# A change to a kernel

A Trainium2 kernel in raw Bass. Each change is traced through the code before it is run; then its result is given, and at the end why.

## The inputs

The reference program's inputs, by name, type and shape:

~~~text
x: float32 [2, 1024, 256]
ctx_1024: float32 [2, 154, 256]
mask_1x1xSxS2_bk1: bool [1, 1, 1024, 154]
L0_xattn_Wq: float32 [256, 1024]
L0_xattn_bq: float32 [1024]
L0_xattn_Wk: float32 [256, 1024]
L0_xattn_bk: float32 [1024]
L0_xattn_Wv: float32 [256, 1024]
L0_xattn_bv: float32 [1024]
L0_xattn_Wo: float32 [1024, 256]
L0_xattn_bo: float32 [256]
L0_ffn_norm_g: float32 [256]
L0_ffn_norm_b: float32 [256]
L0_ffn_slot_g: float32 [256]
L0_ffn_slot_b: float32 [256]
L0_ffn_scale: float32 [1]
L0_ffn_slot_embeds: float32 [16, 64, 256]
L0_ffn_Wg: float32 [16, 256, 512]
L0_ffn_bg: float32 [16, 512]
L0_ffn_Wu: float32 [16, 256, 512]
L0_ffn_bu: float32 [16, 512]
L0_ffn_Wd: float32 [16, 512, 256]
L0_ffn_bd: float32 [16, 256]
~~~

## The kernel

This version passes the check below. Parts that the changes do not touch are left out, as marked.

~~~python
from contextlib import ExitStack
import concourse.bass as bass
from concourse import mybir
P = 128
F32 = mybir.dt.float32
F32R = mybir.dt.float32r
BF16 = mybir.dt.bfloat16
U8 = mybir.dt.uint8
ALU = mybir.AluOpType
ACT = mybir.ActivationFunctionType
AX = mybir.AxisListType.X
EPS = 1e-5
# ... lines 13 to 25 stand in the diff
N2_AT = 20
A_LATE = 2
# ... lines 28 to 35 left out
def attention_schedule(groups, quads):
    steps = groups * quads
    order = []
    for n in range(steps + 2):
        g, q = divmod(n, quads)
        now, nxt, last, before = n < steps, n + 1 < steps, 1 <= n <= steps, n >= 2
        norm, result = q == 1 and g + 1 < groups, q == 1 and g >= 1
        parts = {"Q0": [("Q", n + 1, 0)] * nxt, "Q1": [("Q", n + 1, 1)] * nxt,
                 "S00": [("S", n, 0, 0)] * now, "S01": [("S", n, 0, 1)] * now,
                 "S10": [("S", n, 1, 0)] * now, "S11": [("S", n, 1, 1)] * now,
                 "R0": [("R", n, 0)] * now, "R1": [("R", n - 1, 1)] * last,
                 "T0": [("T", n - 1, 0)] * last, "T1": [("T", n - 1, 1)] * last, "T2": [("T", n - 1, 2)] * last,
                 "PV0": [("PV", n - 2, 0)] * before, "PV1": [("PV", n - 2, 1)] * before,
                 "LN": [("LN", g + 1)] * norm, "XN": [("XN", g + 1)] * norm,
                 "Y0": [("Y", g - 1, 0)] * result, "Y1": [("Y", g - 1, 1)] * result,
                 "xT0": [("xT", g + 1, 0)] * (q == quads - 2 and g + 1 < groups and now),
                 "xT1": [("xT", g + 1, 1)] * (q == quads - 2 and g + 1 < groups and now)}
        for part in STEP.split():
            order += parts[part]
    return order
def later(order, by):
    at = [i + by.get(ev, by.get(ev[0], 0)) for i, ev in enumerate(order)]
    return [order[i] for i in sorted(range(len(order)), key=lambda i: (at[i], i))]
def program(nc, io):
    x, ctx, mask = io["x"], io["ctx_1024"], io["mask_1x1xSxS2_bk1"]
    Wq, bq, Wk, bk = (io["L0_xattn_" + n] for n in ("Wq", "bq", "Wk", "bk"))
    Wv, bv, Wo, bo = (io["L0_xattn_" + n] for n in ("Wv", "bv", "Wo", "bo"))
    norm_g, norm_b, slot_g, slot_b = (io["L0_ffn_" + n] for n in ("norm_g", "norm_b", "slot_g", "slot_b"))
    scale, slot_embeds = io["L0_ffn_scale"], io["L0_ffn_slot_embeds"]
    Wg, bg, Wu, bu, Wd, bd = (io["L0_ffn_" + n] for n in ("Wg", "bg", "Wu", "bu", "Wd", "bd"))
    out, logits_dram = io["out"], io["logits"]
    B, N, D = x.shape
    SK = ctx.shape[1]
    DM = Wq.shape[1]
    DH = 64
    E, SLOTS, _ = slot_embeds.shape
    F = Wg.shape[2]
    KD = D // P
    TILES = B * N // P
    TB = N // P
    GROUPS = TILES // 2
    PAIRS = DM // P
    QUADS = PAIRS // 2
    TAIL = SK - P
    PK = 2 * SK
    T4 = 4 * TAIL
    ES = E * SLOTS
    ST = ES // P
# ... lines 84 to 93 stand in the diff
        at = (t + 1) * len(tail) // ST
        tail.insert(min(at + t, len(tail)), ("seT", t))
    head = attention[:last_q + 1]
    norms = [("SA",)] + [("SB", t) for t in range(ST)]
    for k, ev in enumerate(norms):
        head.insert(head.index(("S", GROUPS // B * QUADS + 1 + k, 0, 0)), ev)
    tail = tail[:N2_AT] + [("N2", 0), ("N2", 1), ("N2", 2)] + tail[N2_AT:] + [("x2T", 0)]
# ... lines 101 to 106 stand in the diff
        logits += [("A", i)] * (i < TILES - A_LATE)
        logits += {TB: [("MX", 0, 0)], TB + 2: [("MB", 0, 0), ("MX", 0, 1)], TB + 4: [("MB", 0, 1)],
                   TB + 5: [("E", 0)], TB + 6: [("E", 1)], TB + 7: [("E", 2)]}.get(i, [])
# ... lines 110 to 131 left out
    acc_no, t_no, s_no, high_no, v_no, tail_no = {}, {}, {}, {}, {}, {}
    for ev in prologue + attention + logits + slots + experts + combine:
        if ev[0] in ("cT", "K", "V", "xT", "Q", "PV", "Y", "seT", "x2T", "MX", "MB", "D", "sT", "HT", "EO", "CO"):
# ... lines 135 to 143 left out
        if ev[0] in ("cT", "K", "xT", "Q", "PV", "seT", "x2T", "sT", "HT"):
            high_no[ev] = len(high_no)
    top = ExitStack()
    top.enter_context(nc.allow_non_contiguous_dma(reason="three bias vectors, one value a partition"))
    def sb(stack, name, shape, dt=F32):
# ... lines 149 to 154 stand in the diff
    ident16 = sb(top, "ident16", [P, P], BF16)
    ones = sb(top, "ones", [P, P])
    x1 = sb(top, "x1", [P, TILES, D])
# ... lines 158 to 161 left out
    mv2 = sb(top, "mv2", [P, TILES, 2])
    rstd2 = sb(top, "rstd2", [P, TILES])
# ... lines 164 to 170 stand in the diff
    def small(name, half, at, shape, dt=F32):
        return nc.alloc_sbuf_tensor_at(name, shape, dt, offset=room + 4 * (half * PAIRS * PK + at))
    bo_b = sb(att, "bo_b", [P, D])
    bq_c = sb(att, "bq_c", [P, PAIRS])
# ... lines 175 to 181 stand in the diff
    vt = halves(att, "vt", [T4, B, QUADS, 4 * DH])
    xn = sb(att, "xn", [P, 2, D])
# ... lines 184 to 191 left out
    xT = halves(att, "xT", [P, KD, 2 * P])
    qT = halves(att, "qT", [P, 2, 2, 2 * P])
    expo = sb(att, "expo", [P, 2, 2, 2, 2, SK])
# ... lines 195 to 201 stand in the diff
    cT = halves(pro, "cT", [P, KD, B, SK])
    cT4 = halves(pro, "cT4", [P, KD, B, 4, TAIL])
    v_f = sb(pro, "v_f", [T4, 2, 4 * DH])
    quad_mask = sb(pro, "quad_mask", [T4, 4, DH])
# ... lines 206 to 227 left out
    at = (ST + 1) * D
# ... lines 229 to 242 left out
    BW = 2 * F + D
# ... lines 244 to 247 left out
    hT = halves(ex, "hT", [P, 2, FT, P])
    lraw = sb(ex, "lraw", [P, 3, ES])
# ... lines 250 to 257 stand in the diff
    cb.close()
    ffn.close()
    assert NS + NT + NA == 8 and NA <= 4
# ... lines 261 to 270 stand in the diff
    d_lld = [sem(f"d_lld{i}") for i in range(3)]
    d_out = [sem(f"d_out{i}") for i in range(2)]
# ... lines 273 to 280 stand in the diff
    recip_ready, norm_ready = sem("recip_ready"), sem("norm_ready")
    t_full, t_high, t_free = sem("t_full"), sem("t_high"), sem("t_free")
    mv2_ready, rstd2_ready = sem("mv2_ready"), sem("rstd2_ready")
    dve_step, pool_step = sem("dve_step"), sem("pool_step")
    se_var, se_rstd, se_ready = sem("se_var"), sem("se_rstd"), sem("se_ready")
    x2_centered, x2_ready, x2_high, x2_low = sem("x2_centered"), sem("x2_ready"), sem("x2_high"), sem("x2_low")
    l_full, l_ready, amax_ready, colmax_ready = sem("l_full"), sem("l_ready"), sem("amax_ready"), sem("colmax_ready")
    diag_ready = sem("diag_ready")
    d_shift, d_exp, d_high, d_low = (sem(s) for s in ("d_shift", "d_exp", "d_high", "d_low"))
    w_high, first_low, gate_low, up_low, down_low, b_high, b_low = (sem(s) for s in (
        "w_high", "first_low", "gate_low", "up_low", "down_low", "b_high", "b_low"))
    gu_full, gate_ready, hid_ready = sem("gu_full"), sem("gate_ready"), sem("hid_ready")
    c_ready, ct_full, ct_high, ct_low, out_ready = (sem(s) for s in (
# ... lines 294 to 296 left out
    def wait_used(eng, ev):
        eng.wait_ge(acc_free, acc_no[ev] + 1)
    def wait_done(eng, ev):
        eng.wait_ge(acc_full, acc_no[ev] + 1)
    def low_made(e, w):
        if w == 0:
            return (first_low, e + 1) if e < 2 else (gate_low, e - 1)
        return (up_low if w == 1 else down_low), e + 1
# ... lines 305 to 351 stand in the diff
        sp.dma_start(sb_b[:], slot_b.unsqueeze(0).to_broadcast([P, D])).then_inc(d_se, 16)
        sp.dma_start(sc_b[:], scale.unsqueeze(0).to_broadcast([P, 1])).then_inc(d_se, 16)
        l_t = logits_dram.rearrange("(t p) s -> p t s", p=P)
        for i in range(TILES):
            sp.wait_ge(l_ready, i + 1)
            sp.dma_start(l_t[:, i], lsb[:, i]).then_inc(d_lst, 16)
        sp.wait_ge(d_shift, ST)
        sp.wait_ge(colmax_ready, TB)
        sp.wait_ge(amax_ready, TB)
        sp.wait_ge(d_lst, 16 * TILES)
        for bias, at in ((bg, 0), (bu, F), (bd, 2 * F)):
            sp.dma_start(b_raw[:, at:at + bias.shape[1]], bias).then_inc(d_bias, 16)
        for i, (e, w) in enumerate(pieces):
            if i >= RAW:
                sp.wait_ge(w_high, i - RAW + 1)
                e0, w0 = pieces[i - RAW]
                sp.wait_ge(*low_made(e0, w0))
# ... lines 369 to 372 left out
        sp.wait_ge(acc_free, SLOTS_END)
        for i in range(TILES + STORE_LAG):
            if i < TILES:
                if i >= 3:
                    sp.wait_ge(ct_full, 2 * (i - 2))
                sp.dma_start(lraw[:, i % 3], l_t[:, i]).then_inc(d_lld[i % 3], 16)
            if i >= STORE_LAG:
                o = i - STORE_LAG
                sp.wait_ge(out_ready, o + 1)
                sp.dma_start(out_t[:, o], outb[:, o % 2]).then_inc(d_out[o % 2], 16)
        for s in d_out:
            sp.wait_ge(s, 16 * TILES // 2)
    @block.gpsimd
    def _(pool):
        steps = [0]
        def link(ins):
            steps[0] += 1
            ins.then_inc(pool_step, 1)
            pool.wait_ge(pool_step, steps[0])
        link(pool.memset(ident[:], 0.0))
# ... lines 393 to 426 stand in the diff
            elif ev[0] == "R":
                _, n, pp = ev
# ... lines 429 to 476 left out
        for ev in prologue + attention + later(logits + slots, LATER_SLOTS_POOL):
            step(ev)
        wait_used(pool, ("D", B * ST - 1))
        for e, w in pieces:
# ... lines 481 to 484 left out
            high, low = weight_piece(e, w)
            pool.tensor_tensor(low, w_raw[:, i % RAW].rearrange("p (k n) -> p k n", k=KD if w == 0 else FT), high,
                               ALU.subtract).then_inc(gate_low if w == 0 else down_low, 1)
    @block.scalar
    def _(act):
# ... lines 490 to 505 stand in the diff
            if e >= 2:
# ... lines 507 to 522 stand in the diff
                ins.then_inc(acc_high, 1)
            elif ev[0] == "V":
                _, b, c, t = ev
                if t == 0:
                    wait_done(act, ev)
# ... lines 528 to 534 stand in the diff
            elif ev[0] == "Q":
# ... lines 536 to 542 stand in the diff
                s = s_no[ev]
                act.wait_ge(s_min, s + 1)
# ... lines 545 to 549 left out
            elif ev[0] == "T":
                _, n, t = ev
# ... lines 552 to 558 stand in the diff
                act.copy(pT[0][0:rows, n % 2, 2 * t:2 * t + tiles],
                         ps[0:rows, NS + k % NT, 0:tiles * 2 * P].rearrange("p (t n) -> p t n", t=tiles))\
                    .then_inc(t_high, 1)
# ... lines 562 to 567 stand in the diff
                high_half(ev, seT[0][:, :, t * P:(t + 1) * P], acc(no)[:, 0:2 * P].rearrange("p (k s) -> p k s", k=KD))
            elif ev[0] == "x2T":
                i = ev[1]
                high_half(ev, x2T[0][:, i % 2], acc(no)[:, 0:2 * P].rearrange("p (k s) -> p k s", k=KD))
                if i == 0:
                    act.wait_ge(acc_free, ATT_END)
# ... lines 574 to 583 left out
            elif ev[0] == "H":
# ... lines 585 to 587 left out
                elif n == 0:
                    act.wait_ge(x2_low, TILES)
# ... lines 590 to 619 left out
            elif ev[0] == "CT":
                _, i, c = ev
# ... lines 622 to 631 left out
        for ev in prologue + attention_act + later(logits + slots, LATER_SLOTS_ACT):
# ... lines 633 to 642 left out
        for ev in later(experts, LATER_EXPERTS_ACT) + combine:
            step(ev)
    @block.vector
    def _(dve):
        steps = [0]
        def link(ins):
            steps[0] += 1
            ins.then_inc(dve_step, 1)
            dve.wait_ge(dve_step, steps[0])
        def low_half(ev, dst, src, high, bias=None):
            dve.wait_ge(acc_high, high_no[ev] + 1)
            if bias is None:
                dve.tensor_tensor(dst, src, high, ALU.subtract).then_inc(acc_free, 1)
            else:
                dve.scalar_tensor_tensor(out=dst, in0=src, scalar=bias, in1=high, op0=ALU.add, op1=ALU.subtract)\
                    .then_inc(acc_free, 1)
        dve.memset(eps[:], EPS)
        dve.memset(mhalf[:], -0.5)
        dve.memset(ones[:], 1.0).then_inc(const_dve, 1)
        def weights_low(e):
            for w in ((0, 1) if e < 2 else (1,)):
                i = piece_no[e, w]
                high, low = weight_piece(e, w)
# ... lines 666 to 697 stand in the diff
                                                   in1=kbd[at, :, 0, p, cols], op0=ALU.add, op1=ALU.subtract)
                ins.then_inc(acc_free, 1)
            elif ev[0] == "V":
                _, b, c, t = ev
                if t == 0:
                    src = acc(no).rearrange("p (q a d) -> p q a d", q=4, a=2)
                    view = [v[:, b, 4 * c:4 * c + 4, :].rearrange("p q (a d) -> p q a d", a=3)[:, :, 0:3:2] for v in vm]
                    dve.wait_ge(v_high, v_no[ev] + 1)
                    dve.tensor_tensor(view[1], src, view[0], ALU.subtract).then_inc(acc_free, 1)
                else:
# ... lines 708 to 721 stand in the diff
                for j in range(2):
                    ins = dve.bn_stats(bst[:, j], x1[:, 2 * g + j])
                link(ins)
                for j in range(2):
                    ins = dve.bn_aggr(bmv[:, j], bst[:, j])
                ins.then_inc(var_ready, 1)
            elif ev[0] == "XN":
# ... lines 729 to 731 left out
                if g:
                    wait_done(dve, ("xT", g - 1, 1))
# ... lines 734 to 737 left out
            elif ev[0] == "xT":
                low_half(ev, xT[1][:, ev[2]], acc(no)[:, 0:2 * P], xT[0][:, ev[2]])
            elif ev[0] == "Q":
# ... lines 741 to 747 stand in the diff
                s = s_no[ev]
                dve.wait_ge(s_full, s + 1)
                if s == 0:
                    dve.wait_ge(mask_ready, 1)
# ... lines 752 to 759 left out
            elif ev[0] == "R":
                _, n, pp = ev
                dve.wait_ge(s_exp, s_no[("S", n, pp, 1)] + 1)
# ... lines 763 to 765 left out
            elif ev[0] == "T":
                _, n, t = ev
# ... lines 768 to 774 stand in the diff
                                  pT[0][0:rows, n % 2, 2 * t:2 * t + tiles], ALU.subtract).then_inc(t_free, 1)
# ... lines 776 to 781 stand in the diff
                i = 2 * g + j
                wait_done(dve, ev)
                dve.wait_ge(xbo_ready, g + 1)
                dve.tensor_tensor(x1[:, i], acc(no)[:, 0:D], x1[:, i], ALU.add).then_inc(acc_free, 1)
# ... lines 786 to 788 left out
            elif ev[0] == "SA":
                dve.wait_ge(d_se, 64)
# ... lines 791 to 827 left out
            elif ev[0] == "L":
# ... lines 829 to 833 left out
                first = lsb[:, i] if i % TB == 0 else colmax[:, b]
# ... lines 835 to 838 left out
            elif ev[0] == "MX":
                _, b, c = ev
# ... lines 841 to 849 left out
            elif ev[0] == "MB":
                _, b, c = ev
# ... lines 852 to 867 left out
            elif ev[0] == "sT":
                b, t = divmod(ev[1], ST)
                dve.wait_ge(acc_high, high_no[ev] + 1)
                for k in range(KD):
                    at = (slice(None), k, slice(2 * t, 2 * t + 2), b)
# ... lines 873 to 903 left out
            elif ev[0] == "CT":
                _, i, c = ev
                k = 2 * i + c
                dve.wait_ge(ct_high, k + 1)
                at = (slice(None), i % 2, slice(4 * c, 4 * c + 4))
                dve.tensor_tensor(combT[1][at].rearrange("p t n -> p (t n)"), ps[:, k % 4, :],
                                  combT[0][at].rearrange("p t n -> p (t n)"), ALU.subtract).then_inc(ct_low, 1)
            elif ev[0] == "CO":
# ... lines 912 to 917 left out
                dve.scalar_tensor_tensor(out=outb[:, i % 2], in0=acc(no)[:, 0:D], scalar=crec[:, i:i + 1],
                                         in1=x1[:, i], op0=ALU.mult, op1=ALU.add).then_inc(out_ready, 1)
                dve.wait_ge(out_ready, i + 1)
                dve.engine_nop().then_inc(acc_free, 1)
        for ev in prologue + attention_dve + later(logits + slots, LATER_SLOTS_DVE):
# ... lines 923 to 931 stand in the diff
        dve.wait_ge(b_high, 1)
        dve.tensor_tensor(b_row[32:32 + E], b_raw[:], b_row[0:E], ALU.subtract).then_inc(b_low, 1)
        weights_low(1)
        for ev in later(experts, LATER_EXPERTS_DVE) + combine:
            step(ev)
    @block.tensor
    def _(pe):
        def bank(ev):
            no = acc_no[ev]
            if no >= NA:
# ... lines 942 to 948 stand in the diff
                    pe.matmul(ps[:, 0, :], ident16[:], ident16[:].unsqueeze(1).to_broadcast([P, 4, P]),
                              start=True, stop=True)
# ... lines 951 to 956 stand in the diff
                                       ident[0:TAIL, 0:TAIL])
                ins.then_inc(acc_full, 1)
            elif ev[0] == "K":
                p = ev[1]
# ... lines 961 to 983 stand in the diff
                                        start=(n == 0 and k == 0), stop=(n == 2 and k == KD - 1))
                ins.then_inc(acc_full, 1)
            elif ev[0] == "xT":
                _, g, k = ev
# ... lines 988 to 992 left out
            elif ev[0] == "Q":
                _, n, pp = ev
                g, q = divmod(n, QUADS)
                p = 2 * q + pp
# ... lines 997 to 1003 stand in the diff
                                        start=(r == 0 and k == 0), stop=(r == 2 and k == KD - 1))
                ins.then_inc(acc_full, 1)
            elif ev[0] == "S":
                _, n, pp, j = ev
# ... lines 1008 to 1016 stand in the diff
                dst = ps[:, s_i % NS, 0:PK]
                for r, (s, m) in enumerate(PASSES):
# ... lines 1019 to 1021 left out
            elif ev[0] == "T":
                _, n, t = ev
# ... lines 1024 to 1036 left out
            elif ev[0] == "PV":
                _, n, pp = ev
                g, q = divmod(n, QUADS)
                b, p = 2 * g // TB, 2 * q + pp
                dst = bank(ev)
# ... lines 1042 to 1047 stand in the diff
                                  start=(r == 0 and h == 0), stop=False)
                    ins = pe.matmul(dst[:, 0:2 * P], vt[s][:, b, q, pp * P:(pp + 1) * P], pT[m][0:T4, n % 2, 4],
                                    start=False, stop=(r == 2))
                ins.then_inc(acc_full, 1)
            elif ev[0] == "Y":
                _, g, j = ev
                dst = bank(ev)
                for p in range(PAIRS):
# ... lines 1056 to 1062 stand in the diff
                ins.then_inc(acc_full, 1)
            elif ev[0] == "seT":
# ... lines 1065 to 1093 left out
            elif ev[0] == "MX":
                _, b, c = ev
# ... lines 1096 to 1101 left out
            elif ev[0] == "MB":
                _, b, c = ev
# ... lines 1104 to 1166 left out
            elif ev[0] == "CT":
                _, i, c = ev
# ... lines 1169 to 1189 left out
        for ev in prologue + attention + logits + slots + experts + combine:
# ... lines 1191 to 1196 left out
def kernel(**inputs):
# ... lines 1198 to 1203 left out
    for name in _INS:
        a = _np.ascontiguousarray(inputs[name])
        arrays[f"in_{name}_dram"] = a
        io[name] = nc.dram_tensor(f"in_{name}_dram", a.shape, _mybir.dt.from_np(a.dtype), kind="ExternalInput").ap()
    shape = inputs["x"].shape
    slots = inputs["L0_ffn_slot_embeds"].shape
    io["out"] = nc.dram_tensor("out_0_dram", shape, _mybir.dt.float32, kind="ExternalOutput").ap()
    io["logits"] = nc.dram_tensor("logits_dram", (shape[0] * shape[1], slots[0] * slots[1]),
# ... lines 1212 to 1215 left out
~~~

## The check

Each version is built for the chip and then run in the instruction-level simulator with its race detector on. The run must end, and the outputs must be finite and agree with the reference within bounds. A version can fail by a data race, a semaphore race, a deadlock, NaN or inf, wrong values, a read of memory that it has not written, or a refusal by the build. The simulator fills memory that was never written with NaN and refuses most reads of bytes that still belong to an earlier tile. The race detector takes semaphore waits and drains, with what follows from them, as order. Queue order serves between TensorE's matmuls and transposes, except in the row-tile case below; on another engine it does not order a compute instruction's write after an earlier compute instruction's read, whatever the distance. It also counts as data races, when nothing orders them, two engines on one PSUM bank and 32-partition quadrant, reads included; two matmuls from different row tiles of one tiling mode into one bank and quadrant; and two Pool instructions in which different Q7 cores both read or both write the same 16 partitions, the cores being counted from each operand's start partition. A wait on an engine's compute instruction covers its earlier compute instructions. Most reads of SBUF or PSUM bytes last written under another tensor's name are refused, padding included.

## Change 1, to the kernel above

~~~diff
--- before.py
+++ after.py
@@ -13,13 +13,27 @@
 MASKED = -1e30
 FAR = 3e38
 NS, NT, NA = 3, 2, 3
-WARM = 16
+WK, WV, WQ, WO = range(4)
 PROLOGUE = [
-    ('K', 0), ('split', 1), ('zeros',), ('K', 2), ('K', 1), ('K', 3), ('K', 4), ('K', 5), ('LN', 0), ('XN', 0),
-    ('K', 6), ('K', 7), ('split', 2), ('V', 0, 0, 0), ('xT', 0, 0), ('V', 0, 0, 1), ('xT', 0, 1), ('V', 0, 1, 1),
-    ('V', 0, 1, 0), ('mask',), ('Q', 0, 0), ('Q', 0, 1), ('V', 1, 0, 0), ('V', 1, 0, 1), ('V', 1, 1, 1),
-    ('V', 1, 1, 0), ('split', 3),
+    ("warm", 4), ("zeros", 0), ("zeros", 1), ("cT", 0), ("split", WK, 0), ("cT", 1), ("warm", 4), ("LN", 0), ("K", 0),
+    ("split", WQ, 0), ("XN", 0), ("K", 1), ("xT", 0, 0), ("xT", 0, 1), ("K", 2), ("mask",), ("zeros", 2), ("Q", 0, 0),
+    ("Q", 0, 1), ("split", WK, 1), ("zeros", 3), ("K", 3),
 ]
+EARLY = {
+    ("Q", 1, 0): [("split", WV, 0), ("K", 4)],
+    ("S", 0, 1, 1): [("K", 5)],
+    ("R", 0, 1): [("split", WQ, 1), ("K", 6), ("cT4",), ("V", 0, 0, 0), ("K", 7), ("V", 0, 0, 1), ("split", WV, 1)],
+    ("LN", 1): [("XB", 0), ("VL", 0, 0)],
+    ("T", 0, 0): [("V", 0, 1, 0)],
+    ("R", 1, 0): [("V", 0, 1, 1)],
+    ("Q", 2, 1): [("VL", 0, 1)],
+    ("T", 0, 1): [("V", 1, 0, 0)],
+    ("S", 1, 1, 1): [("V", 1, 0, 1)],
+    ("R", 1, 1): [("VL", 1, 0), ("V", 1, 1, 0), ("V", 1, 1, 1)],
+    ("S", 2, 0, 1): [("VL", 1, 1)],
+    ("S", 3, 1, 0): [("split", WO, 0)],
+    ("R", 3, 1): [("split", WO, 1)],
+}
 STEP = "R1 LN S00 S01 PV0 T0 Q0 R0 PV1 XN Q1 S10 T1 T2 Y0 Y1 S11 xT0 xT1"
 LATER_DVE = {'R': 3.5, 'T': 0.5, 'SB': 2, 'SA': 2, 'PV': 1, 'XN': -1}
 LATER_ACT = {'S': 3.5, 'Q': 0.5, 'seT': -1, 'T': 0.5}
@@ -84,10 +98,10 @@
     FT = F // P
     DN = D + 2
     assert D == 2 * P and DM == 1024 and ES == 1024 and F == 512 and B == 2 and T4 <= P
-    prologue = [("cT", k) for k in range(KD)] + [("warm", WARM)] + PROLOGUE
-    assert {ev for ev in PROLOGUE if ev[0] in "KV"} == {("K", p) for p in range(PAIRS)} | {
-        ("V", b, c, t) for b in range(B) for c in range(2) for t in range(2)}
-    attention = attention_schedule(GROUPS, QUADS)
+    prologue = list(PROLOGUE)
+    attention = []
+    for ev in attention_schedule(GROUPS, QUADS):
+        attention += EARLY.get(ev, []) + [ev]
     last_q, last_y = attention.index(("Q", GROUPS * QUADS - 1, 1)), attention.index(("Y", GROUPS - 1, 0))
     tail = attention[last_q + 1:last_y]
     for t in range(ST):
@@ -101,6 +115,10 @@
     attention = head + tail + attention[last_y:]
     attention_dve = later(attention, LATER_DVE)
     attention_act = later(attention, LATER_ACT)
+    first = [ev for ev in prologue + attention if ev[0] in ("K", "V")]
+    assert sorted(first) == sorted([("K", p) for p in range(PAIRS)] + [
+        ("V", b, c, t) for b in range(B) for c in range(2) for t in range(2)])
+    LAST_K, LAST_V = [[ev for ev in first if ev[0] == kind][-1] for kind in ("K", "V")]
     logits = []
     for i in range(TILES):
         logits += [("x2T", i + 1)] * (i + 1 < TILES) + [("N2", i + 3)] * (i + 3 < TILES) + [("L", i)]
@@ -149,6 +167,11 @@
         return stack.enter_context(nc.sbuf_tensor(name, shape, dt))
     def halves(stack, name, shape):
         return [sb(stack, name + "_high", shape, F32R), sb(stack, name + "_low", shape, F32R)]
+    def weight_halves(stack, name, shape):
+        high = sb(stack, name + "_high", shape, F32R)
+        at = -(-nc.sbuf_base // 32) * 32
+        low = sb(stack, name + "_low", shape, F32R)
+        return [high, low, nc.alloc_sbuf_tensor_at(name + "_raw", shape, F32, offset=at)]
     def sem(name):
         return top.enter_context(nc.semaphore(name))
     ident = sb(top, "ident", [P, P])
@@ -164,7 +187,7 @@
     neg_amax = sb(top, "neg_amax", [P, TILES])
     csum = sb(top, "csum", [P, TILES])
     crec = sb(top, "crec", [P, TILES])
-    wkq = halves(top, "wkq", [P, KD, DM])
+    wkq = weight_halves(top, "wkq", [P, KD, DM])
     room = -(-nc.sbuf_base // 32) * 32
     att = ExitStack()
     kbd = sb(att, "kbd", [P, B, 2, PAIRS, PK], F32R)
@@ -175,7 +198,7 @@
     bk_c = sb(att, "bk_c", [P, PAIRS])
     bv_c = sb(att, "bv_c", [P, PAIRS])
     maskb = sb(att, "maskb", [P, TB, SK], BF16)
-    wvo = halves(att, "wvo", [P, 2 * DM])
+    wvo = weight_halves(att, "wvo", [P, 2 * DM])
     wv = [w[:, :].rearrange("p (k n) -> p k n", k=KD) for w in wvo]
     wo = [w[:, :].rearrange("p (k n) -> p k n", k=PAIRS) for w in wvo]
     vm = halves(att, "vm", [P, B, PAIRS, 3 * DH])
@@ -195,7 +218,7 @@
     prob = sb(att, "prob", [P, 2, 2, 4, P])
     prob_t = sb(att, "prob_t", [P, 2, 2, 4, TAIL])
     pro = ExitStack()
-    wraw = sb(pro, "wraw", [P, 2, 2 * DM])
+    wk = weight_halves(pro, "wk", [P, KD, DM])
     mask_u8 = sb(pro, "mask_u8", [P, TB, SK], U8)
     ctx_main = sb(pro, "ctx_main", [P, B, D])
     ctx_tail = sb(pro, "ctx_tail", [TAIL, B, D])
@@ -250,8 +273,8 @@
     outb = sb(ex, "outb", [P, 2, D])
     ex.close()
     w_d = [w[:, :, :].rearrange("p r (f d) -> p r f d", f=FT) for w in wkq]
-    b_pick = small("b_pick", 0, 0, [32 + E, E, P], F32R)
-    b_row = small("b_row", 1, 0, [32 + E, BW], F32R)
+    b_pick = small("b_pick", 0, 0, [P, E, P], F32R)
+    b_row = small("b_row", 1, 0, [P, BW], F32R)
     hid = small("hid", 1, BW, [P, 2, F])
     cb = ExitStack()
     combT = halves(cb, "combT", [P, 2, ST, P])
@@ -261,10 +284,9 @@
     ps = top.enter_context(nc.psum_tensor("ps", [P, 8, 512], F32))
     def acc(no):
         return ps[:, NS + NT + no % NA, :]
-    d_ctx, d_bk, d_x, d_small, d_mask, d_gain, d_se = (sem(s) for s in (
-        "d_ctx", "d_bk", "d_x", "d_small", "d_mask", "d_gain", "d_se"))
-    d_w = [sem(f"d_w{i}") for i in range(4)]
-    d_w0 = [sem("d_w0_first"), sem("d_w0_second")]
+    d_ctx, d_bk, d_x, d_small, d_bo, d_mask, d_gain, d_se = (sem(s) for s in (
+        "d_ctx", "d_bk", "d_x", "d_small", "d_bo", "d_mask", "d_gain", "d_se"))
+    d_w = [[sem(f"d_w{w}_first"), sem(f"d_w{w}_second")] for w in ("k", "v", "q", "o")]
     d_raw = [sem(f"d_raw{i}") for i in range(RAW)]
     d_bias = sem("d_bias")
     d_lst = sem("d_lst")
@@ -273,8 +295,9 @@
     const_pool, const_dve, mask_ready = sem("const_pool"), sem("const_dve"), sem("mask_ready")
     zeros_ready, bk_ready = sem("zeros_ready"), sem("bk_ready")
     acc_full, acc_high, acc_free = sem("acc_full"), sem("acc_high"), sem("acc_free")
-    split_high, split_low, late_low = sem("split_high"), sem("split_low"), sem("late_low")
-    v_ready, v_high, v_low = sem("v_ready"), sem("v_high"), sem("v_low")
+    split_high = [sem(f"w{w}_high") for w in ("k", "v", "q", "o")]
+    split_low = [sem(f"w{w}_low") for w in ("k", "v", "q", "o")]
+    v_high, v_low, vm_zeros = sem("v_high"), sem("v_low"), sem("vm_zeros")
     cT4_ready = sem("cT4_ready")
     var_ready, rstd_ready, xn_ready, xbo_ready = sem("var_ready"), sem("rstd_ready"), sem("xn_ready"), sem("xbo_ready")
     s_full, s_min, s_exp = sem("s_full"), sem("s_min"), sem("s_exp")
@@ -305,47 +328,45 @@
     def weight_piece(e, w):
         return [(w_gu[s][:, e % 2, w] if w < 2 else w_d[s][:, e % 2]) for s in range(2)]
     def weight_half(i, c):
-        parts = [w[:, :, :] if i % 2 == 0 else w[:, :].rearrange("p (k n) -> p k n", k=KD) for w in (wkq, wvo)[i % 2]]
-        parts.append(wraw[:, i % 2].rearrange("p (k n) -> p k n", k=KD))
+        parts = [wk, wvo, wkq, wvo][i]
+        if parts is wvo:
+            parts = [w[:, :].rearrange("p (k n) -> p k n", k=KD) for w in parts]
         return [w[:, :, c * 512:(c + 1) * 512] for w in parts]
     def key_blocks(p, src):
         keys = src[:, 0:B * SK].rearrange("p (b s) -> p b s", b=B)
         return [(slice(0, DH), slice(0, SK), keys[0:DH]), (slice(DH, P), slice(SK, PK), keys[DH:P])]
-    def prologue_over(eng):
-        eng.wait_ge(late_low, 6)
+    def keys_over(eng):
+        wait_done(eng, LAST_K)
+        eng.wait_ge(mask_ready, 1)
+    def values_over(eng):
+        wait_done(eng, LAST_V)
         eng.wait_ge(v_low, 2 * B)
-        eng.wait_ge(mask_ready, 1)
-        wait_done(eng, ("V", B - 1, 1, 1))
     block = top.enter_context(nc.Block())
     @block.sync
     def _(sp):
         sp.dma_start(ctx_main[:], ctx[:, 0:P].rearrange("b p d -> p b d")).then_inc(d_ctx, 16)
         sp.dma_start(ctx_tail[:], ctx[:, P:SK].rearrange("b p d -> p b d")).then_inc(d_ctx, 16)
-        weights = [w.rearrange("(k p) n -> p k n", p=P) for w in (Wk, Wv, Wq, Wo)]
-        def load_weights(i):
-            if i >= 2:
-                sp.wait_ge(split_high, 2 * (i - 1))
-                sp.wait_ge(*((split_low, 2) if i == 2 else (late_low, 2)))
-            k = weights[i].shape[1]
-            if i == 0:
-                for c in range(2):
-                    sp.dma_start(weight_half(0, c)[2], weights[0][:, :, c * 512:(c + 1) * 512]).then_inc(d_w0[c], 16)
-                return
-            sp.dma_start(wraw[:, i % 2].rearrange("p (k n) -> p k n", k=k), weights[i]).then_inc(d_w[i], 16)
-        load_weights(0)
+        weights = [w.rearrange("(k p) n -> p k n", p=P) for w in (Wk, Wv, Wq)]
+        def load_half(i, c):
+            sp.dma_start(weight_half(i, c)[2], weights[i][:, :, c * 512:(c + 1) * 512]).then_inc(d_w[i][c], 16)
+        load_half(WK, 0)
         sp.dma_start(bk_c[:], bk.rearrange("(m p) -> p m", p=P)).then_inc(d_bk, 16)
         x_t = x.rearrange("b (t p) d -> p (b t) d", p=P)
         sp.dma_start(x1[:, 0:2], x_t[:, 0:2]).then_inc(d_x, 16)
-        load_weights(1)
-        load_weights(2)
+        load_half(WQ, 0)
         sp.dma_start(bq_c[:], bq.rearrange("(m p) -> p m", p=P)).then_inc(d_small, 16)
         sp.dma_start(bv_c[:], bv.rearrange("(m p) -> p m", p=P)).then_inc(d_small, 16)
-        sp.dma_start(bo_b[:], bo.unsqueeze(0).to_broadcast([P, D])).then_inc(d_small, 16)
+        load_half(WK, 1)
         sp.dma_start(mask_u8[:], mask.rearrange("a b (t p) k -> p (a b t) k", p=P)).then_inc(d_mask, 16)
+        load_half(WV, 0)
+        load_half(WQ, 1)
+        load_half(WV, 1)
+        sp.dma_start(bo_b[:], bo.unsqueeze(0).to_broadcast([P, D])).then_inc(d_bo, 16)
         sp.dma_start(x1[:, 2:TILES], x_t[:, 2:TILES]).then_inc(d_x, 16)
-        load_weights(3)
         sp.dma_start(gain[:], norm_g.unsqueeze(0).to_broadcast([P, D])).then_inc(d_gain, 16)
         sp.dma_start(shift[:], norm_b.unsqueeze(0).to_broadcast([P, D])).then_inc(d_gain, 16)
+        wait_done(sp, LAST_V)
+        sp.dma_start(wo[2], Wo.rearrange("(k p) n -> p k n", p=P)).then_inc(d_w[WO][0], 16)
         sp.wait_ge(s_full, s_no[("S", GROUPS // B * QUADS - 1, 1, 1)] + 1)
         sp.dma_start(se[:], slot_embeds.rearrange("(t e) s d -> (e s) t d", e=P // SLOTS)).then_inc(d_se, 16)
         sp.dma_start(sg_b[:], slot_g.unsqueeze(0).to_broadcast([P, D])).then_inc(d_se, 16)
@@ -393,34 +414,35 @@
         link(pool.affine_select(out=ident[:], in_=ident[:], compare_op=ALU.not_equal, fill=1.0, base=0,
                                 pattern=[[-1, P]], channel_multiplier=1))
         pool.tensor_copy(ident16[:], ident[:]).then_inc(const_pool, 1)
-        link(pool.memset(quad_mask[:], 1.0))
-        link(pool.affine_select(out=quad_mask[:], in_=quad_mask[:], compare_op=ALU.is_ge, fill=0.0, base=0,
-                                pattern=[[-TAIL, 4], [0, DH]], channel_multiplier=1))
-        pool.affine_select(out=quad_mask[:], in_=quad_mask[:], compare_op=ALU.is_ge, fill=0.0, base=TAIL - 1,
-                           pattern=[[TAIL, 4], [0, DH]], channel_multiplier=-1).then_inc(const_pool, 1)
-        for s in range(2):
-            link(pool.memset(vm[s][:].rearrange("p b q (a d) -> p (b q) a d", a=3)[:, :, 1].bitcast(F32), 0.0))
-        link(pool.memset(kbd[0:DH, :, :, :, SK:PK].rearrange("p b s q k -> p (b s q) k").bitcast(F32), 0.0))
-        pool.wait_ge(const_dve, 1)
         def step(ev):
             if ev[0] == "zeros":
-                pool.wait_ge(late_low, 2)
-                link(pool.memset(kbd[DH:P, :, :, :, 0:SK].rearrange("p b s q k -> p (b s q) k").bitcast(F32), 0.0))
+                pairs = slice(2 * ev[1], 2 * ev[1] + 2)
+                link(pool.memset(kbd[0:DH, :, :, pairs, SK:PK].rearrange("p b s q k -> p (b s) q k").bitcast(F32), 0.0))
+                link(pool.memset(kbd[DH:P, :, :, pairs, 0:SK].rearrange("p b s q k -> p (b s) q k").bitcast(F32), 0.0))
                 pool.engine_nop().then_inc(zeros_ready, 1)
-            elif ev[0] == "split":
-                for c in range(2):
-                    high, low, raw = weight_half(ev[1], c)
-                    pool.wait_ge(split_high, 2 * ev[1] + c + 1)
-                    pool.tensor_tensor(low, raw, high, ALU.subtract).then_inc(late_low, 1)
+                if ev[1] == 1:
+                    link(pool.memset(quad_mask[:], 1.0))
+                    link(pool.affine_select(out=quad_mask[:], in_=quad_mask[:], compare_op=ALU.is_ge, fill=0.0, base=0,
+                                            pattern=[[-TAIL, 4], [0, DH]], channel_multiplier=1))
+                    pool.affine_select(out=quad_mask[:], in_=quad_mask[:], compare_op=ALU.is_ge, fill=0.0,
+                                       base=TAIL - 1, pattern=[[TAIL, 4], [0, DH]], channel_multiplier=-1)\
+                        .then_inc(const_pool, 1)
+            elif ev[0] == "split" and ev[1] != WK:
+                _, i, c = ev
+                high, low, raw = weight_half(i, c)
+                pool.wait_ge(split_high[i], c + 1)
+                pool.tensor_tensor(low, raw, high, ALU.subtract).then_inc(split_low[i], 1)
             elif ev[0] == "LN":
                 g = ev[1]
+                if g == 0:
+                    pool.wait_ge(const_dve, 1)
                 pool.wait_ge(var_ready, g + 1)
                 link(pool.tensor_tensor(rstd[:, 0], bmv[:, :, 1], eps[:], ALU.add))
                 pool.tensor_tensor(rstd[:, 1], rstd[:, 0], mhalf[:, 0:2], ALU.pow).then_inc(rstd_ready, 1)
-            elif ev[0] == "XN":
+            elif ev[0] == "XB" or (ev[0] == "XN" and ev[1]):
                 g = ev[1]
                 if g == 0:
-                    pool.wait_ge(d_small, 48)
+                    pool.wait_ge(d_bo, 16)
                 pool.wait_ge(xn_ready, g + 1)
                 pool.tensor_tensor(x1[:, 2 * g:2 * g + 2], x1[:, 2 * g:2 * g + 2],
                                    bo_b[:].unsqueeze(1).to_broadcast([P, 2, D]), ALU.add).then_inc(xbo_ready, 1)
@@ -490,16 +512,13 @@
         def high_half(ev, dst, src, bias=0.0):
             wait_done(act, ev)
             act.activation(dst, src, ACT.Identity, bias=bias).then_inc(acc_high, 1)
-        def split_weights(i):
-            if i:
-                act.wait_ge(d_w[i], 16)
-            if i >= 2:
-                wait_done(act, ("K", PAIRS - 1) if i == 2 else ("V", B - 1, 1, 1))
-            for c in range(2):
-                high, _, raw = weight_half(i, c)
-                if i == 0:
-                    act.wait_ge(d_w0[c], 16)
-                act.activation(high, raw, ACT.Identity, scale=DH ** -0.5 if i == 0 else 1.0).then_inc(split_high, 1)
+        def split_weights(i, c):
+            if i != WO or c == 0:
+                act.wait_ge(d_w[i][c], 16)
+            if i == WO:
+                wait_done(act, LAST_V)
+            high, _, raw = weight_half(i, c)
+            act.activation(high, raw, ACT.Identity, scale=DH ** -0.5 if i == WK else 1.0).then_inc(split_high[i], 1)
         def weights_high(e, w):
             i = piece_no[e, w]
             act.wait_ge(d_raw[i % RAW], 16 * (i // RAW + 1))
@@ -507,16 +526,16 @@
                 act.wait_ge(gu_full, e - 1) if w < 2 else wait_done(act, ("EO", e - 2))
             act.copy(weight_piece(e, w)[0],
                      w_raw[:, i % RAW].rearrange("p (k n) -> p k n", k=KD if w < 2 else FT)).then_inc(w_high, 1)
-        split_weights(0)
-        act.wait_ge(bk_ready, 1)
         def step(ev):
             no = acc_no.get(ev)
             if ev[0] == "cT":
                 high_half(ev, cT[0][:, ev[1]], acc(no)[:, 0:B * SK].rearrange("p (b s) -> p b s", b=B))
             elif ev[0] == "split":
-                split_weights(ev[1])
+                split_weights(ev[1], ev[2])
             elif ev[0] == "K":
                 p = ev[1]
+                if p == 0:
+                    act.wait_ge(bk_ready, 1)
                 wait_done(act, ev)
                 for at, cols, src in key_blocks(p, acc(no)):
                     ins = act.activation(kbd[at, :, 0, p, cols], src, ACT.Identity, bias=bk_c[at, p:p + 1])
@@ -528,7 +547,7 @@
                     act.copy(vm[0][:, b, 4 * c:4 * c + 4, :].rearrange("p q (a d) -> p q a d", a=3)[:, :, 0:3:2],
                              acc(no).rearrange("p (q a d) -> p q a d", q=4, a=2)).then_inc(v_high, 1)
                 else:
-                    act.wait_ge(v_ready, tail_no[ev] + 1)
+                    wait_used(act, ev)
                     act.copy(vt[0][:, b, 2 * c:2 * c + 2, :], v_f[:]).then_inc(v_high, 1)
             elif ev[0] == "xT":
                 high_half(ev, xT[0][:, ev[2]], acc(no)[:, 0:2 * P])
@@ -536,7 +555,7 @@
                 _, n, pp = ev
                 p = 2 * (n % QUADS) + pp
                 if n == 0:
-                    act.wait_ge(d_small, 48)
+                    act.wait_ge(d_small, 32)
                 high_half(ev, qT[0][:, n % 2, pp], acc(no)[:, 0:2 * P], bq_c[:, p:p + 1])
             elif ev[0] == "S":
                 _, n, pp, j = ev
@@ -552,7 +571,7 @@
                 k = t_no[ev]
                 act.wait_ge(t_full, k + 1)
                 if n == 0:
-                    prologue_over(act)
+                    keys_over(act)
                 if n >= 2:
                     wait_done(act, ("PV", n - 2, 1))
                 rows, tiles = (P, 2) if t < 2 else (T4, 1)
@@ -562,6 +581,8 @@
             elif ev[0] == "PV":
                 _, n, pp = ev
                 p = 2 * (n % QUADS) + pp
+                if n == 0:
+                    values_over(act)
                 high_half(ev, oT[0][:, p], acc(no)[:, 0:2 * P], bv_c[:, p:p + 1])
             elif ev[0] == "seT":
                 t = ev[1]
@@ -666,32 +687,37 @@
                 dve.wait_ge(w_high, i + 1)
                 dve.tensor_tensor(low, w_raw[:, i % RAW].rearrange("p (k n) -> p k n", k=KD), high, ALU.subtract)\
                     .then_inc(up_low if w else first_low, 1)
-        dve.wait_ge(d_bk, 16)
-        dve.tensor_scalar(bk_c[:], bk_c[:], DH ** -0.5, None, ALU.mult).then_inc(bk_ready, 1)
-        for c in range(2):
-            high, low, raw = weight_half(0, c)
-            dve.wait_ge(split_high, c + 1)
-            dve.scalar_tensor_tensor(out=low, in0=raw, scalar=DH ** -0.5, in1=high, op0=ALU.mult,
-                                     op1=ALU.subtract).then_inc(split_low, 1)
-        dve.wait_ge(bk_ready, 1)
-        dve.wait_ge(const_pool, 2)
+        for s in range(2):
+            dve.memset(vm[s][:].rearrange("p b q (a d) -> p (b q) a d", a=3)[:, :, 1].bitcast(F32), 0.0)\
+                .then_inc(vm_zeros, 1)
         def step(ev):
             no = acc_no.get(ev)
             if ev[0] == "cT":
                 k = ev[1]
                 low_half(ev, cT[1][:, k], acc(no)[:, 0:B * SK].rearrange("p (b s) -> p b s", b=B), cT[0][:, k])
-                if k == KD - 1:
-                    wait_used(dve, ev)
-                    for s in range(2):
-                        for kk in range(KD):
-                            ins = dve.tensor_copy(cT4[s][:, kk],
-                                                  cT[s][:, kk, :, P:SK].unsqueeze(2).to_broadcast([P, B, 4, TAIL]))
-                    ins.then_inc(cT4_ready, 1)
+            elif ev[0] == "cT4":
+                wait_used(dve, ("cT", KD - 1))
+                for s in range(2):
+                    for kk in range(KD):
+                        ins = dve.tensor_copy(cT4[s][:, kk],
+                                              cT[s][:, kk, :, P:SK].unsqueeze(2).to_broadcast([P, B, 4, TAIL]))
+                ins.then_inc(cT4_ready, 1)
+            elif ev[0] == "split" and ev[1] == WK:
+                _, i, c = ev
+                high, low, raw = weight_half(i, c)
+                dve.wait_ge(split_high[i], c + 1)
+                dve.scalar_tensor_tensor(out=low, in0=raw, scalar=DH ** -0.5, in1=high, op0=ALU.mult,
+                                         op1=ALU.subtract).then_inc(split_low[i], 1)
+                if c == 0:
+                    dve.wait_ge(d_bk, 16)
+                    dve.tensor_scalar(bk_c[:], bk_c[:], DH ** -0.5, None, ALU.mult).then_inc(bk_ready, 1)
             elif ev[0] == "mask":
                 dve.wait_ge(d_mask, 16)
                 dve.tensor_scalar(maskb[:], mask_u8[:], MASKED, None, ALU.mult).then_inc(mask_ready, 1)
             elif ev[0] == "K":
                 p = ev[1]
+                if p == 0:
+                    dve.wait_ge(bk_ready, 1)
                 dve.wait_ge(acc_high, high_no[ev] + 1)
                 for at, cols, src in key_blocks(p, acc(no)):
                     ins = dve.scalar_tensor_tensor(out=kbd[at, :, 1, p, cols], in0=src, scalar=bk_c[at, p:p + 1],
@@ -708,14 +734,18 @@
                     wait_done(dve, ev)
                     if tail_no[ev]:
                         dve.wait_ge(v_low, tail_no[ev])
+                    else:
+                        dve.wait_ge(const_pool, 2)
                     dve.tensor_tensor(v_f[:], acc(no)[0:T4, :].rearrange("p (q n) -> p q n", q=2),
                                       quad_mask[:].rearrange("p a d -> p (a d)").unsqueeze(1).to_broadcast([T4, 2, 4 * DH]),
-                                      ALU.mult).then_inc(v_ready, 1)
-                    dve.wait_ge(v_high, v_no[ev] + 1)
-                    dve.tensor_tensor(vt[1][:, b, 2 * c:2 * c + 2, :], v_f[:], vt[0][:, b, 2 * c:2 * c + 2, :],
-                                      ALU.subtract).then_inc(v_low, 1)
-                    dve.wait_ge(v_low, tail_no[ev] + 1)
-                    dve.engine_nop().then_inc(acc_free, 1)
+                                      ALU.mult).then_inc(acc_free, 1)
+            elif ev[0] == "VL":
+                _, b, c = ev
+                tail = ("V", b, c, 1)
+                wait_used(dve, tail)
+                dve.wait_ge(v_high, v_no[tail] + 1)
+                dve.tensor_tensor(vt[1][:, b, 2 * c:2 * c + 2, :], v_f[:], vt[0][:, b, 2 * c:2 * c + 2, :],
+                                  ALU.subtract).then_inc(v_low, 1)
             elif ev[0] == "LN":
                 g = ev[1]
                 dve.wait_ge(d_x, 16 if g == 0 else 32)
@@ -741,7 +771,7 @@
                 _, n, pp = ev
                 p = 2 * (n % QUADS) + pp
                 if n == 0:
-                    dve.wait_ge(d_small, 48)
+                    dve.wait_ge(d_small, 32)
                 low_half(ev, qT[1][:, n % 2, pp], acc(no)[:, 0:2 * P], qT[0][:, n % 2, pp], bq_c[:, p:p + 1])
             elif ev[0] == "S":
                 _, n, pp, j = ev
@@ -768,7 +798,7 @@
                 k = t_no[ev]
                 dve.wait_ge(t_high, k + 1)
                 if n == 0:
-                    prologue_over(dve)
+                    keys_over(dve)
                 rows, tiles = (P, 2) if t < 2 else (T4, 1)
                 dve.tensor_tensor(pT[1][0:rows, n % 2, 2 * t:2 * t + tiles],
                                   ps[0:rows, NS + k % NT, 0:tiles * 2 * P].rearrange("p (t n) -> p t n", t=tiles),
@@ -776,6 +806,8 @@
             elif ev[0] == "PV":
                 _, n, pp = ev
                 p = 2 * (n % QUADS) + pp
+                if n == 0:
+                    values_over(dve)
                 low_half(ev, oT[1][:, p], acc(no)[:, 0:2 * P], oT[0][:, p], bv_c[:, p:p + 1])
             elif ev[0] == "Y":
                 _, g, j = ev
@@ -923,9 +955,8 @@
             step(ev)
         dve.wait_ge(d_lst, 16 * TILES)
         dve.memset(b_row[:].bitcast(F32), 0.0)
-        rows = slice(0, 32 + E)
-        dve.tensor_tensor(b_pick[:], ident[rows, 0:E].unsqueeze(2).to_broadcast([32 + E, E, P]),
-                          ident[rows, 32:32 + E].unsqueeze(2).to_broadcast([32 + E, E, P]), ALU.add)\
+        dve.tensor_tensor(b_pick[:], ident[:, 0:E].unsqueeze(2).to_broadcast([P, E, P]),
+                          ident[:, 32:32 + E].unsqueeze(2).to_broadcast([P, E, P]), ALU.add)\
             .then_inc(const_dve, 1)
         weights_low(0)
         dve.wait_ge(const_dve, 3)
@@ -942,7 +973,6 @@
                 pe.wait_ge(acc_free, no - NA + 1)
             return acc(no)
         pe.wait_ge(const_pool, 1)
-        pe.wait_ge(d_ctx, 32)
         def step(ev):
             if ev[0] == "warm":
                 for _ in range(ev[1]):
@@ -951,6 +981,8 @@
             elif ev[0] == "cT":
                 dst = bank(ev)
                 k = ev[1]
+                if k == 0:
+                    pe.wait_ge(d_ctx, 32)
                 for b in range(B):
                     pe.transpose(dst[:, b * SK:b * SK + P], ctx_main[:, b, k * P:(k + 1) * P], ident[:])
                     ins = pe.transpose(dst[:, b * SK + P:(b + 1) * SK], ctx_tail[:, b, k * P:(k + 1) * P],
@@ -961,23 +993,23 @@
                 dst = bank(ev)
                 if p == 0:
                     wait_used(pe, ("cT", KD - 1))
-                pe.wait_ge(split_low, 1 + p // 4)
+                pe.wait_ge(split_low[WK], 1 + p // 4)
                 for n, (s, m) in enumerate(PASSES):
                     for k in range(KD):
-                        ins = pe.matmul(dst[:, 0:B * SK], wkq[s][:, k, p * P:(p + 1) * P],
+                        ins = pe.matmul(dst[:, 0:B * SK], wk[s][:, k, p * P:(p + 1) * P],
                                         cT[m][:, k].rearrange("p b s -> p (b s)"),
                                         start=(n == 0 and k == 0), stop=(n == 2 and k == KD - 1))
                 ins.then_inc(acc_full, 1)
             elif ev[0] == "V":
                 _, b, c, t = ev
                 dst = bank(ev)
-                pe.wait_ge(split_high, 3 + c)
-                if (b, c, t) == (0, 0, 0):
+                pe.wait_ge(split_high[WV], 1 + c)
+                if t == 1:
                     pe.wait_ge(cT4_ready, 1)
                 rows = P if t == 0 else T4
                 for n, (s, m) in enumerate(PASSES):
                     if m == 1:
-                        pe.wait_ge(late_low, 1 + c)
+                        pe.wait_ge(split_low[WV], 1 + c)
                     for k in range(KD):
                         lhs = cT[s][:, k, b, 0:P] if t == 0 else cT4[s][:, k, b].rearrange("p a t -> p (a t)")
                         ins = pe.matmul(dst[0:rows, :], lhs, wv[m][:, k, c * F:(c + 1) * F],
@@ -997,7 +1029,7 @@
                 dst = bank(ev)
                 wait_used(pe, ("xT", g, 1))
                 if n <= QUADS:
-                    pe.wait_ge(late_low, 3 + p // 4)
+                    pe.wait_ge(split_low[WQ], 1 + p // 4)
                 for r, (s, m) in enumerate(PASSES):
                     for k in range(KD):
                         ins = pe.matmul(dst[:, 0:2 * P], wkq[s][:, k, p * P:(p + 1) * P], xT[m][:, k],
@@ -1008,9 +1040,9 @@
                 g, q = divmod(n, QUADS)
                 s_i, tile = s_no[ev], 2 * g + j
                 b, p = tile // TB, 2 * q + pp
-                if s_i == 0:
-                    wait_used(pe, ("K", PAIRS - 1))
-                    pe.wait_ge(zeros_ready, 1)
+                if n < QUADS and j == 0:
+                    wait_used(pe, ("K", p))
+                    pe.wait_ge(zeros_ready, n + 1)
                 if s_i >= NS:
                     pe.wait_ge(s_min, s_i - NS + 1)
                 wait_used(pe, ("Q", n, pp))
@@ -1042,6 +1074,8 @@
                 pe.wait_ge(t_free, t_no[("T", n, 2)] + 1)
                 if n == 0:
                     pe.wait_ge(v_low, 2 * B)
+                    pe.wait_ge(vm_zeros, 2)
+                    wait_used(pe, LAST_V)
                 for r, (s, m) in enumerate(PASSES):
                     for h in range(2):
                         pe.matmul(dst[:, 0:2 * P], vm[s][:, b, p, h * DH:h * DH + P], pT[m][:, n % 2, 2 * pp + h],
@@ -1056,7 +1090,7 @@
                     if p >= PAIRS - 2:
                         wait_used(pe, ("PV", QUADS * g + QUADS - 1, p - PAIRS + 2))
                     if g == 0 and p == 0:
-                        pe.wait_ge(late_low, 6)
+                        pe.wait_ge(split_low[WO], 2)
                     for r, (s, m) in enumerate(PASSES):
                         ins = pe.matmul(dst[:, 0:D], oT[s][:, p, j * P:(j + 1) * P], wo[m][:, p],
                                         start=(p == 0 and r == 0), stop=(p == PAIRS - 1 and r == 2))
~~~

### Trace

1. Hunks in diff order.
- Constants: `PROLOGUE` is rewritten with `("split", W, half)`, `("zeros", n)`; `EARLY` hangs K, V, VL, XB, cT4 and splits on attention events.
- Scheduling: `EARLY` is spliced in; `LAST_K` and `LAST_V` are computed.
- SBUF: `weight_halves` makes high, low, and a `_raw` name over low; `wk` replaces `wraw`; `b_pick` and `b_row` grow to 128 partitions.
- Semaphores: `d_bo`, `d_w[i][c]`, per-weight `split_high`/`split_low`, `vm_zeros`; `v_ready` and `late_low` go.
- SP: half loads go straight to raw; `wo[2]` loads after `LAST_V`.
- Pool: zeros by quad, quad mask moved, WV/WQ/WO low halves, XB.
- ACT: per-half splits, `keys_over`, `values_over`.
- DVE: `vm` zeros, cT4, WK low, VL. PE: waits renamed, moved and added; K reads `wk`.

2. Raw over low. Does a read meet another name's bytes? The DMA writes `wkq_raw`; ACT reads raw into high; Pool waits `split_high[i]` at c+1, then runs `tensor_tensor(low, raw, high)`. Input and output match element by element. PE reads low only after `split_low`. Halves occupy different columns, so raw half 1 is not touched by low half 0. WK is the same on DVE; it has two tensor inputs, and the Trainium skill's VectorE page gives the two-port mode to single-source instructions only, so exact overlap is harmless. The names agree at each read.

3. Reuse of `wvo` for Wo. SP runs `wait_done(sp, LAST_V)` before writing `wo[2]`. The last V matmul follows every V on PE, and PE had waited for `split_high[WV]` and `split_low[WV]` at 2, so ACT's raw reads and Pool's writes are behind it. ACT repeats the wait before overwriting high. `weight_half(3, c)` uses the k=2 view; the two halves still cover all 2048 elements. Nothing of Wv survives to be read.

4. Space. `wraw` was 2×2048×4 = 16384 B; `wk` high plus low is 2×2×1024×4 = 16384 B. No growth; `b_row` and `b_pick` gain rows, not bytes per partition.

5. Order from step 0, numbered: 0 S000, 1 S001, 2 WV0, 3 K4, 4 Q10, 5 R00, 6 Q11, 7 S010, 8 K5, 9 S011, 10 WQ1, 11 K6, 12 cT4, 13 V000, 14 K7, 15 V001, 16 WV1, 17 R01, 18 XB0, 19 VL00, 20 LN1, 21 S100, 22 S101, 23 V010, 24 T00, 25 Q20, 26 V011, 27 R10, 28 XN1, 29 VL01, 30 Q21, 31 S110, 32 V100, 33 T01, 34 T02, 35 V101, 36 S111, 37 VL10, 38 V110, 39 V111, 40 R11, 42 VL11, 44 PV00.

6. Are the single counters `acc_free` and `acc_high` still raised in number order? In the attention order on DVE only PV moves among bank users, by 1, and a tie goes to the smaller index. On ACT Q moves by 0.5. K, V and Q keep their order, so acc number n is the n-th increment. VL raises no `acc_free`.

7. Deadlock. DVE runs R00 at 8.5, wanting exp of S001, on ACT at 4.5. R01 at 20.5 wants S011, on ACT at 12.5. Pool takes R01 at 17, then XB0, then LN1; DVE's XN1 at 27 wants Pool's LN1, which wants DVE R01 at 20.5, earlier. V010 at 23 wants WV1: ACT 16, Pool 16 after R00 and WQ1, both satisfiable. Q20 wants `split_low[WQ]` 2, Pool's 10. S100 wants K2; S200 wants K4 at 3; S3 wants K6, K7. PV00 wants `v_low` 4: VL11 at 42 on DVE follows ACT's V111 at 39. In the prologue, Q00 wants WQ0 and zeros 0 precede S000. `Y` of group 0 comes at step 5, after WO1 at step 4. No cycle appears in the printed waits.

8. `v_f`, a single buffer. DVE writes it and raises `acc_free`; ACT waits `wait_used(act, ev)` and copies; VL waits `v_high` and subtracts. The next tail waits `v_low` at tail_no: V011 (26) after VL00 (19), V101 (35) after VL01 (29), V111 (39) after VL10 (37). VL's `v_high` wait puts ACT's read before the next overwrite. The bank itself is read by DVE alone.

9. Overlay of the prologue memory. T now writes `pT` after `keys_over` only, while V still reads cT and cT4 at 26 to 39. Can pT hit cT? The `pT` index range shows 2×5×256×4 = 10240 B a half, 20480 B in all. Ahead of cT stand `wk` 16384, `mask_u8`, `ctx_main` 2048 and `ctx_tail` 2048: 20480 plus the mask. If pT comes first in the overlay, it ends below cT, and everything under it is finished at `LAST_K` and `mask_ready`. The overlay's allocation order is left out; the sizes fit. `oT` is written after `values_over`, which covers v_f, cT and cT4.

10. Zero regions and constants. `vm` zeros come from DVE and PE waits `vm_zeros` 2 before PV00. kbd zeros for pairs 2n and 2n+1 raise `zeros_ready` to n+1, which S(n) awaits. The memset at partition 64 shifts the Pool cores; the linked memset before it and its own link order it on both sides. `quad_mask` raises `const_pool` to 2, awaited by the first V tail. `bk_c` is awaited through `bk_ready` by ACT and DVE at K0. The eps and mhalf wait moved to LN0, their first printed Pool use.

11. Semaphores. `d_small` now totals 32 and both printed waits ask 32; `d_bo` asks 16. `d_w` has at most one DMA per semaphore. `d_x` is shared by two loads with a wait at 16; the Trainium skill's DMA page warns of such sharing. The earlier version put no wait on `d_x` between these two DMAs either, so the detector's view of this pair is unaltered, though it is a residual doubt.

12. `b_pick` and `b_row`. `dve.memset(b_row[:])` zeroes all 128 rows and the add fills every row of `b_pick`, both inputs starting at partition 0. Extra rows contribute zero. The matmul lines are left out.

13. Weighing. No printed line gives a certain fault. The riskiest access is T00's write of pT while V is unfinished, closed by `keys_over` and the 20480-byte fit; the unseen overlay order and `d_x` are the remaining doubts. The forecast is a pass.

Verdict before the run: it passes the check (chance of passing: 77 in 100).

### Result

The version failed with a semaphore race.

~~~text
SemaphoreRace: DVE (I-2625) waits for semaphore $102 d_x >= 16, which can be met by SP (I-76) (incremented it to 16) and also by SP (I-86) (incremented it to 32): on hardware the wait may pass after either.
~~~

## Trying a fix

Step 11 noted this and dismissed it: SP's two `d_x` loads (I-76, I-86) raise it to 16 and 32, while DVE's LN 0 wait (I-2625) asks 16. The second increment needs ordering; `sp.wait_ge(d_x, 16)` supplies it without changing the total.

~~~diff
--- before.py
+++ after.py
@@ -363,4 +363,5 @@
         load_half(WV, 1)
         sp.dma_start(bo_b[:], bo.unsqueeze(0).to_broadcast([P, D])).then_inc(d_bo, 16)
+        sp.wait_ge(d_x, 16)
         sp.dma_start(x1[:, 2:TILES], x_t[:, 2:TILES]).then_inc(d_x, 16)
         sp.dma_start(gain[:], norm_g.unsqueeze(0).to_broadcast([P, D])).then_inc(d_gain, 16)
~~~

SP issues the second load only after the first has raised `d_x` to 16, so the later increments follow those that DVE counted and cannot satisfy its wait early. Group 1 and later still ask 32. The first load depends on no engine, so no deadlock arises. The other printed shared load semaphores are awaited at their totals. The remaining risk is a second fault in the overlay or in left-out lines. Chance of passing: 77 in 100.

The patched version passed the check.

The run confirms that the ordered second load lets this check pass; the version was not run on a chip. It cures the fault, giving up the overlap of the two x loads: SP's later loads also wait behind the first. Not true is "The other printed shared load semaphores are awaited at their totals": `d_raw` is awaited at `16 * (i // RAW + 1)`, with its reuse gated by `w_high`, and the waits on `d_gain`, `d_bias` and `d_lld` are not printed.

## Why change 1 failed

The Trainium skill's DMA page gives the rule: up to 16 engines each post a +1, so early completions of a second DMA can fill the count of the first. An uncounted increment is safe once ordered after the wait or after the counted increments. In the changed version no printed line gave that order. A chip could be harmed: `bn_stats` could read part of `x1[:, 0:2]` before it lands.

The trace in hindsight. Step 11 had both increments and the wait at 16, then excused them because "the earlier version put no wait on `d_x` between these two DMAs either". It took the detector's view to be "unaltered" without comparing the orders. In the old SP order the second x load came after `load_weights(2)`, which waits for `split_high` 2 and `split_low` 2; the new order has no wait between the two x loads, and `("LN", 0)` moved ahead of `("K", 0)`. Those old waits order the second load neither after DVE's `LN` wait, because DVE raises `split_low` before it reaches `LN`, nor after the first load's increments, which no printed line awaits before those raises. Those waits therefore do not establish why the old kernel passed, and its pass says nothing about the chip. Step 13 should have counted the sharing as a fault to settle, not as a remaining doubt. Its sentence "No printed line gives a certain fault" is false. The positions in step 5 and the 20480 bytes in step 9 hold.

To carry over. When a change reorders loads or drops waits on the issuing engine, list each DMA semaphore with two or more loads and a wait below their total. Such a wait is sound if the later load's increments are ordered after that wait or after the increments that it counts; where instead, as in the message here, it can be met by one load and also by the other, adding that order, as the patch does, or giving the loads separate semaphores cures it.
